# A change to a kernel

A Trainium2 kernel in raw Bass for eight cores. Each change is traced through the code before it is run; then its result is given, and at the end why.

## The inputs

From the reference program:

~~~python
kernel_name = 'mk_conv_preact_d1_conv_nhwc64_936563'
_drawn_inputs = setup_inputs
def setup_inputs(seed: int = 0):
    np.random.seed(seed)
    _w = jnp.asarray
    def _rec_inputs():
        import jax
        import jax.numpy as jnp
        _gk = jax.random.key(seed)
        x = -1.504e-05 + 0.9999 * jax.random.normal(jax.random.fold_in(_gk, 1), (1024, 64, 14, 64), jnp.float32)
        return x
    x = _rec_inputs()
    def _L0_conv_setup():
        import jax, jax.numpy as jnp
        import numpy as np
        EMB = 64
        SEQ = 14
        C = 64
        B = 1024
        LN_EPS = 1e-05
        key = jax.random.key(seed)
        ks = jax.random.split(key, 8)
        s = 1.0 / np.sqrt(EMB)
        return {'x': jax.random.normal(ks[0], (B, C, SEQ, EMB), dtype=jnp.float32), 'w_c': jax.random.normal(ks[1], (SEQ, SEQ), dtype=jnp.float32) * (1.0 / np.sqrt(SEQ)), 'Wq': jax.random.normal(ks[2], (EMB, EMB), dtype=jnp.float32) * s, 'bq': jax.random.normal(ks[3], (EMB,), dtype=jnp.float32) * 0.01, 'Wk': jax.random.normal(ks[4], (EMB, EMB), dtype=jnp.float32) * s, 'bk': jax.random.normal(ks[5], (EMB,), dtype=jnp.float32) * 0.01, 'Wv': jax.random.normal(ks[6], (EMB, EMB), dtype=jnp.float32) * s, 'bv': jax.random.normal(ks[7], (EMB,), dtype=jnp.float32) * 0.01, 'ln_g': jnp.ones((SEQ,), dtype=jnp.float32), 'ln_b': jnp.zeros((SEQ,), dtype=jnp.float32)}
    _L0_conv_all = _L0_conv_setup()
    _L0_conv_in = {k: v for k, v in _L0_conv_all.items() if k in ('w_c', 'Wq', 'bq', 'Wk', 'bk', 'Wv', 'bv', 'ln_g', 'ln_b', )}
    del _L0_conv_all
    return {
        "x": x,
        "L0_conv_w_c": _L0_conv_in["w_c"],
        "L0_conv_Wq": _L0_conv_in["Wq"],
        "L0_conv_bq": _L0_conv_in["bq"],
        "L0_conv_Wk": _L0_conv_in["Wk"],
        "L0_conv_bk": _L0_conv_in["bk"],
        "L0_conv_Wv": _L0_conv_in["Wv"],
        "L0_conv_bv": _L0_conv_in["bv"],
        "L0_conv_ln_g": _L0_conv_in["ln_g"],
        "L0_conv_ln_b": _L0_conv_in["ln_b"],
    }
def setup_inputs(seed=0):
    import zlib
    import numpy as np
    out = dict(_drawn_inputs(seed))
    spreads = {'L0_conv_ln_g': (1.0, 0.6), 'L0_conv_ln_b': (0.0, 2.0)}
    factors = {'L0_conv_bq': 57.636, 'L0_conv_bk': 64.0, 'L0_conv_bv': 5.651}
    for name, (base, spread) in spreads.items():
        noise = np.random.default_rng([zlib.crc32(name.encode()), seed]).standard_normal(out[name].shape)
        drawn = base * np.exp(spread * noise) if base else spread * noise
        out[name] = jnp.asarray(drawn.astype(out[name].dtype))
    for name, factor in factors.items():
        out[name] = (out[name] * factor).astype(out[name].dtype)
    return out
~~~

## The kernel

This version passes the check below. Lines that stand in the diff are not repeated here, as marked.

~~~python
from contextlib import ExitStack
import numpy as np
import concourse.bass as bass
from concourse import mybir
F32 = mybir.dt.float32
ALU = mybir.AluOpType
ACT = mybir.ActivationFunctionType
AX_X = mybir.AxisListType.X
CORES = 8
P = 128
QUAD = 32
PAIR = 2
# ... lines 13 to 39 stand in the diff
        def psum(name, shape):
            return ctx.enter_context(nc.psum_tensor(name, shape, F32))
        def sem(name):
            return ctx.enter_context(nc.semaphore(name))
# ... lines 44 to 50 stand in the diff
        half_all = part["half"].rearrange("p (n s) -> p n s", s=PAIR)
        minus_half = sb("minus_half", [P, GN_PAIRS])
# ... lines 53 to 62 stand in the diff
        gnsq = sb("gnsq", [P, GN_PAIRS])
        gvar = sb("gvar", [P, GN_PAIRS])
# ... lines 65 to 70 stand in the diff
        esum = sb("esum", [P, NB])
        cent = sb("cent", [P, NB, SEQ])
        cg = sb("cg", [P, NB, SEQ])
        sq = sb("sq", [P, NB, SEQ])
        ssum = sb("ssum", [P, NB])
        lve = sb("lve", [P, NB])
        lln = sb("lln", [P, NB])
        lrs0 = sb("lrs0", [P, NB])
        nw = [sb(f"nw{n}", [P, NB]) for n in range(3)]
        lrs = sb("lrs", [P, NB])
        t1 = sb("t1", [P, NB, SEQ])
        t2 = sb("t2", [P, NB, SEQ])
        tmax = sb("tmax", [P, NB])
        t3 = sb("t3", [P, NB, SEQ])
        ex = sb("ex", [P, NB, SEQ])
        den = sb("den", [P, NB])
        rden = sb("rden", [P, NB])
# ... lines 88 to 102 stand in the diff
        weights_mm = sem("weights_mm")
# ... lines 104 to 109 stand in the diff
        gm_mm = sem("gm_mm")
        gneg_ready = sem("gneg_ready")
        gnsq_ready = sem("gnsq_ready")
# ... lines 113 to 125 stand in the diff
        mix_mm = sem("mix_mm")
        esum_ready = sem("esum_ready")
        cent_ready = sem("cent_ready")
        cg_ready = sem("cg_ready")
        sq_ready = sem("sq_ready")
        ssum_ready = sem("ssum_ready")
        lve_ready = sem("lve_ready")
        lln_ready = sem("lln_ready")
        lrs0_ready = sem("lrs0_ready")
        nw_ready = sem("nw_ready")
        lrs_ready = sem("lrs_ready")
        t1_ready = sem("t1_ready")
        t2_ready = sem("t2_ready")
        tmax_ready = sem("tmax_ready")
        t3_ready = sem("t3_ready")
        ex_ready = sem("ex_ready")
        den_ready = sem("den_ready")
        rden_ready = sem("rden_ready")
        rdens_ready = sem("rdens_ready")
        att_ready = sem("att_ready")
        att_t_ready = sem("att_t_ready")
# ... lines 147 to 155 stand in the diff
                eng.wait_ge(semaphore, value)
        def has(q):
            return 0 <= q < NP
        def unit(u):
# ... lines 160 to 186 stand in the diff
        def _(pool):
            nc.gpsimd.memset(minus_half[:], -0.5).then_inc(cleared, 1)
# ... lines 189 to 199 stand in the diff
                k = q % B_SLOTS
                pool.wait_ge(gvar_ready, groups(q))
# ... lines 202 to 209 stand in the diff
                nc.gpsimd.tensor_tensor(t3[:], t2[:], tmax[:].unsqueeze(2).to_broadcast([P, NB, SEQ]),
                                        ALU.subtract).then_inc(t3_ready, 1)
            def centred_times_weight(u):
                pool.wait_ge(cent_ready, u + 1)
                after(pool, t1_ready, u)
                nc.gpsimd.tensor_tensor(cg[:], cent[:], g_all[:], ALU.mult).then_inc(cg_ready, 1)
            def normalise_attention(u):
                pool.wait_ge(rden_ready, u + 1)
                nc.gpsimd.tensor_tensor(rden_s[:], rden[:].unsqueeze(2).to_broadcast([P, NB, PAIR]), half_all,
                                        ALU.mult).then_inc(rdens_ready, 1)
                pool.wait_ge(rdens_ready, u + 1)
                after(pool, att_t_ready, u)
                nc.gpsimd.tensor_tensor(
                    att[:, :, 0:ROWS].rearrange("p n (s k) -> p n s k", s=PAIR),
                    ex[:].unsqueeze(2).to_broadcast([P, NB, PAIR, SEQ]),
                    rden_s[:].unsqueeze(3).to_broadcast([P, NB, PAIR, SEQ]),
                    ALU.mult).then_inc(att_ready, 1)
            def layer_norm(u):
                pool.wait_ge(lrs0_ready, u + 1)
                pool.wait_ge(lve_ready, u + 1)
                nc.gpsimd.tensor_tensor(nw[0][:], lrs0[:], lrs0[:], ALU.mult).then_inc(nw_ready, 1)
                pool.wait_ge(nw_ready, 3 * u + 1)
                nc.gpsimd.tensor_tensor(nw[1][:], nw[0][:], lve[:], ALU.mult).then_inc(nw_ready, 1)
                pool.wait_ge(nw_ready, 3 * u + 2)
                nc.gpsimd.tensor_tensor(nw[2][:], three[:], nw[1][:], ALU.subtract).then_inc(nw_ready, 1)
                pool.wait_ge(nw_ready, 3 * u + 3)
                nc.gpsimd.tensor_tensor(lrs[:], nw[2][:], lrs0[:], ALU.mult).then_inc(lrs_ready, 1)
                pool.wait_ge(cg_ready, u + 1)
                pool.wait_ge(lrs_ready, u + 1)
                nc.gpsimd.tensor_tensor(t1[:], cg[:], lrs[:].unsqueeze(2).to_broadcast([P, NB, SEQ]),
                                        ALU.mult).then_inc(t1_ready, 1)
                pool.wait_ge(t1_ready, u + 1)
                after(pool, t3_ready, u)
                nc.gpsimd.tensor_tensor(t2[:], t1[:], b_all[:], ALU.add).then_inc(t2_ready, 1)
# ... lines 244 to 255 stand in the diff
                    if unit(u):
                        layer_norm(u)
        @block.scalar
        def _(act):
            act.dma_start(const[:], consts).then_inc(const_loaded, DMA)
            nc.scalar.preload_act_table_set("natural_log_exp_and_others")
            act.wait_ge(cleared, CLEARED)
            def energies_out(q):
                act.wait_ge(e_mm, q + 1)
                after(act, mix_mm, (q // UNIT - 2) + 1)
                nc.scalar.activation(en[:, q // UNIT % 2, q % UNIT].rearrange("p n s k -> p (n s k)"),
# ... lines 267 to 288 stand in the diff
                act.wait_ge(aggr_ready, q + 1)
                after(act, gm_mm, groups(q - 2 * GN_PAIRS))
                m, n = q // GN_PAIRS % 2, q % GN_PAIRS
                nc.scalar.activation(mean_sq[:, m, n:n + 1], moments[:, m, n, 0:1],
                                     ACT.Square).then_inc(mean_sq_ready, 1)
            def squares(u):
                act.wait_ge(cent_ready, u + 1)
                after(act, ssum_ready, u)
                nc.scalar.activation(sq[:], cent[:], ACT.Square).then_inc(sq_ready, 1)
            def exponential(u):
                act.wait_ge(t3_ready, u + 1)
                after(act, att_ready, u)
                nc.scalar.activation(ex[:], t3[:], ACT.Exp).then_inc(ex_ready, 1)
            def first_rsqrt(u):
                act.wait_ge(ssum_ready, u + 1)
                nc.scalar.activation(lln[:], ssum[:], ACT.Ln, bias=ln_eps[:, 0:1],
                                     scale=1.0 / SEQ).then_inc(lln_ready, 1)
                after(act, nw_ready, 3 * u)
                nc.scalar.activation(lve[:], ssum[:], ACT.Identity, bias=ln_eps[:, 0:1],
                                     scale=1.0 / SEQ).then_inc(lve_ready, 1)
                act.wait_ge(lln_ready, u + 1)
                after(act, lrs_ready, u)
                nc.scalar.activation(lrs0[:], lln[:], ACT.Exp, scale=-0.5).then_inc(lrs0_ready, 1)
            for q in STEPS:
                u = q // UNIT - 1
                if has(q - 1):
                    energies_out(q - 1)
# ... lines 316 to 343 stand in the diff
                after(dve, mean_sq_ready, q - 2 * GN_PAIRS + 1)
                nc.vector.bn_aggr(moments[:, q // GN_PAIRS % 2, q % GN_PAIRS],
                                  stats[:, q % 2].rearrange("p j t -> p (j t)")).then_inc(aggr_ready, 1)
# ... lines 347 to 353 stand in the diff
                k = q % B_SLOTS
                dve.wait_ge(gneg_ready, groups(q))
                nc.vector.tensor_tensor(gnsq[:], group_moments[:, :, 0], gneg[:, k:k + GN_PAIRS],
                                        ALU.mult).then_inc(gnsq_ready, 1)
            def group_variance(q):
                dve.wait_ge(gnsq_ready, groups(q))
                after(dve, gve_ready, groups(q - GN_PAIRS))
# ... lines 361 to 377 stand in the diff
                nc.vector.reduce_sum(esum[:], mixed, AX_X).then_inc(esum_ready, 1)
            def centre(u):
                dve.wait_ge(esum_ready, u + 1)
                after(dve, cg_ready, u)
                after(dve, sq_ready, u)
                nc.vector.scalar_tensor_tensor(
                    out=cent[:], in0=esum[:].unsqueeze(2).to_broadcast([P, NB, SEQ]), scalar=-1.0 / SEQ,
                    in1=mixed, op0=ALU.mult, op1=ALU.add).then_inc(cent_ready, 1)
            def square_sums(u):
                dve.wait_ge(sq_ready, u + 1)
                after(dve, lrs0_ready, u)
                nc.vector.reduce_sum(ssum[:], sq[:], AX_X).then_inc(ssum_ready, 1)
            def maxima(u):
                dve.wait_ge(t2_ready, u + 1)
                nc.vector.reduce_max(tmax[:], t2[:], AX_X).then_inc(tmax_ready, 1)
            def denominators(u):
                dve.wait_ge(ex_ready, u + 1)
                nc.vector.reduce_sum(den[:], ex[:], AX_X).then_inc(den_ready, 1)
            def reciprocals(u):
                dve.wait_ge(den_ready, u + 1)
                after(dve, rdens_ready, u)
# ... lines 399 to 421 stand in the diff
                s = q + STATS_LEAD
# ... lines 423 to 458 stand in the diff
            for b in range(SETS):
                nc.tensor.matmul(ps_h[batch(b), 0, 0:EMB], part["wq"], part["wk"],
                                 start=True, stop=True).then_inc(weights_mm, 1)
                nc.tensor.matmul(ps_h[batch(b), 0, EMB:EMB + 1], part["wk"], part["bq"],
# ... lines 463 to 511 stand in the diff
                for s in range(PAIR):
                    m = nc.tensor.matmul(mixed, part[f"mix{s}"],
# ... lines 514 to 561 stand in the diff
        layout[name] = (at, rows, n)
        at += n
    return layout, at
def packed(w_c, Wq, bq, Wk, bk, Wv, bv, ln_g, ln_b, nb):
    seq, emb = w_c.shape[0], Wq.shape[0]
    layout, width = const_layout(seq, emb, nb)
    const = np.zeros((P, width), np.float32)
    def put(name, a):
        at, rows, n = layout[name]
        const[0:rows, at:at + n] = a
    row = np.arange(P)
    put("group", np.where(row[:, None] // GN_GROUP == row[None, :] // GN_GROUP, np.float32(1 / GN_GROUP), 0))
    for s in range(PAIR):
        mix = np.zeros((P, P), np.float32)
        for r in range(P // QUAD):
            at = slice(QUAD * r + seq * s, QUAD * r + seq * (s + 1))
# ... lines 578 to 583 stand in the diff
    put("bv", np.tile(bv, SETS)[:, None])
    put("ln_g", np.tile(ln_g, nb)[None, :])
    put("ln_b", np.tile(ln_b, nb)[None, :])
    half = np.stack([(row % QUAD) // seq == s for s in range(PAIR)], 1).astype(np.float32)
    put("half", np.tile(half, nb))
    return const
def kernel(x, L0_conv_w_c, L0_conv_Wq, L0_conv_bq, L0_conv_Wk, L0_conv_bk, L0_conv_Wv, L0_conv_bv,
           L0_conv_ln_g, L0_conv_ln_b):
    import concourse.bacc as bacc
    from concourse.bass_utils import run_bass_kernel_spmd
# ... lines 594 to 607 stand in the diff
    args.append(nc.dram_tensor("out_t", (pairs, P, C * SEQ), F32, kind="ExternalOutput").ap())
    conv_preact_kernel(nc, *args, SEQ, EMB)
    r = run_bass_kernel_spmd(nc, cores, core_ids=list(range(CORES)))
    out = np.stack([r.results[c]["out_t"] for c in range(CORES)])
    return np.ascontiguousarray(
        out.reshape(CORES, pairs, SETS, EMB, C, SEQ).transpose(0, 1, 2, 4, 5, 3)).reshape(B, C, SEQ, EMB)
~~~

## The check

Each version is built for the chip and then run in the instruction-level simulator with its race detector on. The run must end, and the outputs must be finite and agree with the reference within bounds. A version can fail by a data race, a semaphore race, a deadlock, NaN or inf, wrong values, a read of memory that it has not written, or a refusal by the build. The simulator fills memory that was never written with NaN and refuses most reads of bytes that still belong to an earlier tile. The race detector takes semaphore waits and drains, with what follows from them, as order. Queue order serves between TensorE's matmuls and transposes, except in the row-tile case below; on another engine it does not order a compute instruction's write after an earlier compute instruction's read, whatever the distance. It also counts as data races, when nothing orders them, two engines on one PSUM bank and 32-partition quadrant, reads included; two matmuls from different row tiles of one tiling mode into one bank and quadrant; and two Pool instructions in which different Q7 cores both read or both write the same 16 partitions, the cores being counted from each operand's start partition. A wait on an engine's compute instruction covers its earlier compute instructions. Most reads of SBUF or PSUM bytes last written under another tensor's name are refused, padding included.

## Change 1, to the kernel above

~~~diff
--- before.py
+++ after.py
@@ -13,27 +13,33 @@
 SETS = 2
 SIDES = 2
 UNIT = 2
-X_SLOTS = 14
+SIDE_BLOCKS = 8
+FOUR = 64
+X_SLOTS = 16
 V_SLOTS = 8
 W_SLOTS = 4
 RES_SLOTS = 4
 B_SLOTS = 16
-O_LAG = 3 * UNIT
-STATS_LEAD = 4
+BD_SLOTS = 2
+O_LAG = 7
+STATS_LEAD = 5
 GN_PAIRS = 2
 GN_GROUP = 2
 GN_EPS = 1e-5
 LN_EPS = 1e-5
 def conv_preact_kernel(nc, x_t, consts, out_t, SEQ, EMB):
     NP, _, COLS = x_t.shape
-    HALF = COLS // SIDES
+    GROUPS = COLS // FOUR
     ROWS = PAIR * SEQ
-    N = HALF // ROWS
+    DATA = 2 * ROWS
+    HALF = GROUPS // 2 * DATA
+    N = GROUPS
+    BLOCKS = SIDE_BLOCKS
     NB = UNIT * N
     NU = NP // UNIT
     SCALE = float(EMB) ** -0.5
-    assert NP % UNIT == 0 and NP % GN_PAIRS == 0 and X_SLOTS % GN_PAIRS == 0
-    assert SETS * EMB == P and ROWS <= QUAD and HALF <= 512 and N * EMB == 1024 and UNIT * N * SEQ <= 448
+    assert NP % UNIT == 0 and NP % GN_PAIRS == 0 and UNIT == GN_PAIRS and GROUPS == 2 * BLOCKS
+    assert SETS * EMB == P and ROWS <= QUAD and DATA <= FOUR and HALF <= 448 and UNIT * N * SEQ <= 448
     with ExitStack() as ctx:
         def sb(name, shape, dt=F32):
             return ctx.enter_context(nc.sbuf_tensor(name, shape, dt))
@@ -44,7 +50,7 @@
         layout, width = const_layout(SEQ, EMB, NB)
         const = sb("const", [P, width])
         part = {name: const[0:rows, at:at + n] for name, (at, rows, n) in layout.items()}
-        aw = sb("aw", [P, 2 * EMB])
+        aw = sb("aw", [P, P + EMB])
         w_col = sb("w_col", [P, 1])
         g_all = sb("g_all", [P, NB, SEQ])
         b_all = sb("b_all", [P, NB, SEQ])
@@ -53,10 +59,10 @@
         three = sb("three", [P, NB])
         ln_eps = sb("ln_eps", [P, 1])
         xt = sb("xt", [P, X_SLOTS, COLS])
-        res = sb("res", [P, RES_SLOTS, SIDES, HALF])
-        wts = sb("wts", [P, W_SLOTS, 2 * EMB])
-        ht = sb("ht", [P, SIDES, HALF])
-        vs = sb("vs", [P, V_SLOTS, N, EMB])
+        res = sb("res", [P, RES_SLOTS, 2 * HALF])
+        wts = sb("wts", [P, W_SLOTS, P + EMB])
+        hbd = sb("hbd", [P, 2, 2 * GROUPS, SETS, QUAD])
+        vs = sb("vs", [P, V_SLOTS, SETS, BLOCKS, EMB])
         stats = sb("stats", [P, 2, SIDES, 6])
         moments = sb("moments", [P, 2, GN_PAIRS, 2])
         mean_sq = sb("mean_sq", [P, 2, GN_PAIRS])
@@ -65,6 +71,7 @@
         gve = sb("gve", [P, GN_PAIRS])
         gneg = sb("gneg", [P, B_SLOTS])
         gscale = sb("gscale", [P, B_SLOTS])
+        gshift = sb("gshift", [P, B_SLOTS])
         h_bias = sb("h_bias", [P, B_SLOTS])
         o_bias = sb("o_bias", [P, B_SLOTS])
         en = sb("en", [P, 2, UNIT, N, PAIR, SEQ])
@@ -88,15 +95,18 @@
         rden_s = sb("rden_s", [P, NB, PAIR])
         att = sb("att", [P, NB, QUAD])
         att_t = sb("att_t", [P, 2, UNIT, N, QUAD])
+        att_bd = sb("att_bd", [P, BD_SLOTS, UNIT, SETS, 2, BLOCKS, QUAD])
         ps_h = psum("ps_h", [P, SIDES, 512])
-        ps_v = psum("ps_v", [P, N, EMB])
+        ps_v = psum("ps_v", [P, SETS, BLOCKS * EMB])
         ps_e = psum("ps_e", [P, 512])
         ps_m = psum("ps_m", [P, 512])
-        ps_o = psum("ps_o", [P, SIDES, 512])
+        ps_o = psum("ps_o", [P, 2, 512])
         mixed = ps_m[:, 0:NB * SEQ].rearrange("p (n k) -> p n k", k=SEQ)
         at_small = NB * SEQ
         group_moments = ps_m[:, at_small:at_small + 2 * GN_PAIRS].rearrange("p (n t) -> p n t", t=2)
-        bias_sums = ps_m[:, at_small + 2 * GN_PAIRS:at_small + 2 * GN_PAIRS + 2]
+        at_bias = at_small + 2 * GN_PAIRS
+        h_sums = ps_m[:, at_bias:at_bias + GN_PAIRS]
+        o_sums = ps_m[:, at_bias + GN_PAIRS:at_bias + 2 * GN_PAIRS]
         const_loaded = sem("const_loaded")
         cleared = sem("cleared")
         scaled = sem("scaled")
@@ -104,6 +114,7 @@
         weights_done = sem("weights_done")
         xt_loaded = [sem(f"xt_loaded{k}") for k in range(X_SLOTS)]
         stored = [sem(f"stored{k}") for k in range(RES_SLOTS)]
+        att_moved = [sem(f"att_moved{k}") for k in range(BD_SLOTS)]
         bn_ready = sem("bn_ready")
         aggr_ready = sem("aggr_ready")
         mean_sq_ready = sem("mean_sq_ready")
@@ -113,13 +124,14 @@
         gvar_ready = sem("gvar_ready")
         gve_ready = sem("gve_ready")
         gscale_ready = sem("gscale_ready")
+        gshift_ready = sem("gshift_ready")
         wts_ready = sem("wts_ready")
         bias_mm = sem("bias_mm")
         h_bias_ready = sem("h_bias_ready")
         o_bias_ready = sem("o_bias_ready")
         h_mm = sem("h_mm")
         v_mm = sem("v_mm")
-        ht_ready = sem("ht_ready")
+        hbd_ready = sem("hbd_ready")
         vs_ready = sem("vs_ready")
         e_mm = sem("e_mm")
         en_ready = sem("en_ready")
@@ -147,9 +159,9 @@
         o_mm = sem("o_mm")
         res_ready = sem("res_ready")
         DMA = 16
-        CLEARED = 7
-        WEIGHTS = 3
-        TILES = SETS * SIDES
+        CLEARED = 9
+        WEIGHTS = 2 + SETS
+        MOVES = 2 * SETS * 2
         block = ctx.enter_context(nc.Block())
         def after(eng, semaphore, value):
             if value > 0:
@@ -160,27 +172,46 @@
             return 0 <= u < NU
         def fills(q, slots=X_SLOTS):
             return (q // slots + 1) * DMA
+        def moves(u):
+            return (u // BD_SLOTS + 1) * MOVES * DMA
         def groups(q):
             return q // GN_PAIRS + 1
         def columns(q, at=0, n=COLS):
             return xt[:, q % X_SLOTS, at:at + n]
+        def data_columns(q, j):
+            return columns(q, j * COLS // 2, COLS // 2).rearrange("p (g w) -> p g w", w=FOUR)[:, :, 0:DATA]
         def batch(b):
             return slice(EMB * b, EMB * b + EMB)
-        def side(b):
-            return EMB * (SETS - 1 - b)
-        STEPS = range(-STATS_LEAD, NP + O_LAG + 1)
+        STEPS = range(-STATS_LEAD, NP + O_LAG)
         @block.sync
         def _(sp):
             def load(q):
                 sp.dma_start(columns(q), x_t[q]).then_inc(xt_loaded[q % X_SLOTS], DMA)
+            def store(q):
+                k = q % RES_SLOTS
+                sp.wait_ge(res_ready, 2 * (q + 1))
+                sp.dma_start(out_t[q], res[:, k]).then_inc(stored[k], DMA)
+            def move_attention(u):
+                k = u % BD_SLOTS
+                sp.wait_ge(att_t_ready, u + 1)
+                after(sp, o_mm, UNIT * (u - BD_SLOTS + 1))
+                for c in range(2):
+                    for b in range(SETS):
+                        for j in range(2):
+                            rows, to = FOUR * c + QUAD * b, FOUR * c + ROWS * j
+                            sp.dma_start(att_bd[to:to + ROWS, k, :, b, j],
+                                         att_t[rows:rows + ROWS, u % 2, :, BLOCKS * j:BLOCKS * (j + 1)]
+                                         ).then_inc(att_moved[k], DMA)
             for q in range(X_SLOTS):
                 load(q)
-            for o in range(NP):
-                sp.wait_ge(res_ready, o + 1)
-                k = o % RES_SLOTS
-                sp.dma_start(out_t[o], res[:, k].rearrange("p j c -> p (j c)")).then_inc(stored[k], DMA)
-                if has(o + X_SLOTS):
-                    load(o + X_SLOTS)
+            for q in STEPS:
+                o, u = q - O_LAG, (q - STATS_LEAD) // UNIT
+                if has(o):
+                    store(o)
+                    if has(o + X_SLOTS):
+                        load(o + X_SLOTS)
+                if q % UNIT == 1 and unit(u):
+                    move_attention(u)
             for k in range(RES_SLOTS):
                 sp.wait_ge(stored[k], len(range(k, NP, RES_SLOTS)) * DMA)
         @block.gpsimd
@@ -189,11 +220,14 @@
             nc.gpsimd.memset(three[:], 3.0).then_inc(cleared, 1)
             nc.gpsimd.memset(ln_eps[:], LN_EPS).then_inc(cleared, 1)
             nc.gpsimd.memset(att[:], 0.0).then_inc(cleared, 1)
+            nc.gpsimd.memset(aw[:], 0.0).then_inc(cleared, 1)
             pool.wait_ge(const_loaded, DMA)
             nc.gpsimd.tensor_scalar(g_all[:].rearrange("p n k -> p (n k)"), part["ln_g"], SCALE / 2, None,
                                     ALU.mult).then_inc(scaled, 1)
             nc.gpsimd.tensor_scalar(b_all[:].rearrange("p n k -> p (n k)"), part["ln_b"], SCALE, None,
                                     ALU.mult).then_inc(scaled, 1)
+            nc.gpsimd.memset(hbd[:], 0.0).then_inc(cleared, 1)
+            nc.gpsimd.memset(att_bd[:], 0.0).then_inc(cleared, 1)
             pool.wait_ge(scaled, 2)
             pool.wait_ge(cleared, CLEARED)
             def group_scale(q):
@@ -202,8 +236,12 @@
                 after(pool, gscale_ready, groups(q - GN_PAIRS))
                 nc.gpsimd.tensor_scalar(gve[:], gvar[:], 0.0, GN_EPS, ALU.max, ALU.add).then_inc(gve_ready, 1)
                 pool.wait_ge(gve_ready, groups(q))
+                after(pool, o_bias_ready, groups(q - B_SLOTS))
                 nc.gpsimd.tensor_tensor(gscale[:, k:k + GN_PAIRS], gve[:], minus_half[:],
                                         ALU.pow).then_inc(gscale_ready, 1)
+                pool.wait_ge(gscale_ready, groups(q))
+                nc.gpsimd.tensor_tensor(gshift[:, k:k + GN_PAIRS], gneg[:, k:k + GN_PAIRS], gscale[:, k:k + GN_PAIRS],
+                                        ALU.mult).then_inc(gshift_ready, 1)
             def softmax_shift(u):
                 pool.wait_ge(tmax_ready, u + 1)
                 after(pool, ex_ready, u)
@@ -244,12 +282,12 @@
             for q in STEPS:
                 u = q // UNIT - 1
                 if q % UNIT == 0:
+                    if has(q + 2):
+                        group_scale(q + 2)
                     if unit(u - 1):
                         softmax_shift(u - 1)
                     if unit(u):
                         centred_times_weight(u)
-                    if has(q + 2):
-                        group_scale(q + 2)
                 else:
                     if unit(u - 1):
                         normalise_attention(u - 1)
@@ -267,22 +305,27 @@
                                      ps_e[:, 0:HALF], ACT.Copy).then_inc(en_ready, 1)
             def h_out(q):
                 k = q % B_SLOTS
-                act.wait_ge(h_mm, TILES * (q + 1))
-                act.wait_ge(h_bias_ready, q + 1)
-                after(act, e_mm, q)
-                nc.scalar.activation(ht[:], ps_h[:, :, 0:HALF], ACT.Identity, bias=h_bias[:, k:k + 1],
-                                     scale=gscale[:, k:k + 1]).then_inc(ht_ready, 1)
+                act.wait_ge(h_mm, q + 1)
+                act.wait_ge(h_bias_ready, groups(q))
+                after(act, e_mm, q - 1)
+                for b in range(SETS):
+                    nc.scalar.activation(
+                        hbd[batch(b), q % 2, :, b, 0:ROWS].rearrange("p (y h) w -> p y h w", y=SIDES),
+                        ps_h[batch(b), :, 0:HALF].rearrange("p y (h w) -> p y h w", w=ROWS),
+                        ACT.Identity, bias=h_bias[batch(b), k:k + 1],
+                        scale=gscale[batch(b), k:k + 1]).then_inc(hbd_ready, 1)
             def v_out(q):
-                act.wait_ge(v_mm, TILES * (q + 1))
+                act.wait_ge(v_mm, SETS * (q + 1))
                 after(act, o_mm, q - V_SLOTS + 1)
-                nc.scalar.activation(vs[:, q % V_SLOTS], ps_v[:], ACT.Copy).then_inc(vs_ready, 1)
+                nc.scalar.activation(vs[:, q % V_SLOTS].rearrange("p b i e -> p b (i e)"), ps_v[:],
+                                     ACT.Copy).then_inc(vs_ready, 1)
             def scaled_weights(q):
                 k = q % B_SLOTS
                 act.wait_ge(gscale_ready, groups(q))
                 if q == 0:
                     act.wait_ge(weights_done, WEIGHTS)
-                after(act, v_mm, TILES * (q - W_SLOTS + 1))
-                after(act, h_mm, TILES * (q - W_SLOTS + 1))
+                after(act, v_mm, SETS * (q - W_SLOTS + 1))
+                after(act, h_mm, q - W_SLOTS + 1)
                 nc.scalar.activation(wts[:, q % W_SLOTS], aw[:], ACT.Copy,
                                      scale=gscale[:, k:k + 1]).then_inc(wts_ready, 1)
             def squared_mean(q):
@@ -316,28 +359,27 @@
                 if q % UNIT == 1 and unit(u):
                     first_rsqrt(u)
                 if has(q):
-                    h_out(q)
                     v_out(q)
-                if q % UNIT == 0:
-                    if unit(u):
-                        squares(u)
-                    if unit(u - 1):
-                        exponential(u - 1)
+                if q % UNIT == 0 and unit(u - 1):
+                    exponential(u - 1)
                 if has(q + 2):
                     scaled_weights(q + 2)
+                if q % UNIT == 0 and unit(u):
+                    squares(u)
+                if has(q + 1):
+                    h_out(q + 1)
                 if has(q + STATS_LEAD):
                     squared_mean(q + STATS_LEAD)
         @block.vector
         def _(dve):
-            nc.vector.memset(ps_e[:], 0.0).then_inc(cleared, 1)
             nc.vector.memset(ps_m[:], 0.0).then_inc(cleared, 1)
-            nc.vector.memset(ps_v[:], 0.0).then_inc(cleared, 1)
+            nc.vector.memset(ps_o[:], 0.0).then_inc(cleared, 1)
             def statistics(q, j):
                 k = q % X_SLOTS
                 if j == 0:
                     dve.wait_ge(xt_loaded[k], fills(q))
                     after(dve, aggr_ready, q - 1)
-                nc.vector.bn_stats(stats[:, q % 2, j], columns(q, HALF * j, HALF)).then_inc(bn_ready, 1)
+                nc.vector.bn_stats(stats[:, q % 2, j], data_columns(q, j)).then_inc(bn_ready, 1)
             def channel_variance(q):
                 dve.wait_ge(bn_ready, SIDES * (q + 1))
                 after(dve, gm_mm, groups(q - 2 * GN_PAIRS))
@@ -347,7 +389,7 @@
             def group_negated(q):
                 k = q % B_SLOTS
                 dve.wait_ge(gm_mm, groups(q))
-                after(dve, bias_mm, 2 * TILES * (q - B_SLOTS + GN_PAIRS))
+                after(dve, gshift_ready, groups(q - B_SLOTS))
                 nc.vector.tensor_scalar(gneg[:, k:k + GN_PAIRS], group_moments[:, :, 0], -1.0, None,
                                         ALU.mult).then_inc(gneg_ready, 1)
             def group_square(q):
@@ -361,17 +403,16 @@
                 nc.vector.tensor_tensor(gvar[:], group_moments[:, :, 1], gnsq[:], ALU.add).then_inc(gvar_ready, 1)
             def biases(q):
                 k = q % B_SLOTS
-                dve.wait_ge(bias_mm, 2 * TILES * (q + 1))
-                if q % UNIT == 1 and unit(q // UNIT - 1):
-                    dve.wait_ge(mix_mm, q // UNIT)
-                if q % GN_PAIRS == 1 and has(q + 1):
-                    dve.wait_ge(gm_mm, groups(q + 1))
+                dve.wait_ge(bias_mm, groups(q))
+                if unit(q // UNIT - 2):
+                    dve.wait_ge(mix_mm, q // UNIT - 1)
                 dve.wait_ge(gscale_ready, groups(q))
-                after(dve, ht_ready, q - B_SLOTS + 1)
-                after(dve, res_ready, q - B_SLOTS + 1)
-                nc.vector.tensor_scalar(h_bias[:, k:k + 1], bias_sums[:, 0:1], w_col[:, 0:1],
-                                        gscale[:, k:k + 1], ALU.add, ALU.mult).then_inc(h_bias_ready, 1)
-                nc.vector.tensor_scalar(o_bias[:, k:k + 1], bias_sums[:, 1:2], part["bv"], None,
+                after(dve, hbd_ready, SETS * (q - B_SLOTS + GN_PAIRS))
+                after(dve, res_ready, 2 * (q - B_SLOTS + GN_PAIRS))
+                nc.vector.scalar_tensor_tensor(out=h_bias[:, k:k + GN_PAIRS], in0=h_sums, scalar=w_col[:, 0:1],
+                                               in1=gscale[:, k:k + GN_PAIRS], op0=ALU.add,
+                                               op1=ALU.mult).then_inc(h_bias_ready, 1)
+                nc.vector.tensor_scalar(o_bias[:, k:k + GN_PAIRS], o_sums, part["bv"], None,
                                         ALU.add).then_inc(o_bias_ready, 1)
             def row_sums(u):
                 dve.wait_ge(mix_mm, u + 1)
@@ -399,23 +440,27 @@
                 nc.vector.reciprocal(rden[:], den[:]).then_inc(rden_ready, 1)
             def transpose_attention(u):
                 dve.wait_ge(att_ready, u + 1)
-                after(dve, o_mm, UNIT * (u - 1))
+                if unit(u - 2):
+                    dve.wait_ge(att_moved[u % BD_SLOTS], moves(u - 2))
                 nc.vector.transpose(att_t[:, u % 2].rearrange("p u n c -> p (u n c)"),
                                     att[:].rearrange("p n c -> p (n c)")).then_inc(att_t_ready, 1)
             def result(q):
                 k = q % B_SLOTS
                 dve.wait_ge(o_mm, q + 1)
-                dve.wait_ge(o_bias_ready, q + 1)
                 after(dve, stored[q % RES_SLOTS], fills(q - RES_SLOTS, RES_SLOTS))
-                nc.vector.scalar_tensor_tensor(
-                    out=res[:, q % RES_SLOTS], in0=ps_o[:, :, 0:HALF], scalar=o_bias[:, k:k + 1],
-                    in1=columns(q).rearrange("p (j c) -> p j c", j=SIDES),
-                    op0=ALU.add, op1=ALU.add).then_inc(res_ready, 1)
+                for c in range(2):
+                    nc.vector.scalar_tensor_tensor(
+                        out=res[:, q % RES_SLOTS].rearrange("p (i c w) -> p i c w", c=2, w=DATA)[:, :, c],
+                        in0=ps_o[:, c, 0:HALF].rearrange("p (i w) -> p i w", w=DATA), scalar=o_bias[:, k:k + 1],
+                        in1=columns(q).rearrange("p (i c w) -> p i c w", c=2, w=FOUR)[:, :, c, 0:DATA],
+                        op0=ALU.add, op1=ALU.add).then_inc(res_ready, 1)
             def product_of_weights():
                 dve.wait_ge(const_loaded, DMA)
-                nc.vector.tensor_copy(aw[:, EMB:2 * EMB], part["wv"]).then_inc(weights_done, 1)
+                dve.wait_ge(cleared, CLEARED)
+                nc.vector.tensor_copy(aw[:, P:P + EMB], part["wv"]).then_inc(weights_done, 1)
                 dve.wait_ge(weights_mm, 2 * SETS)
-                nc.vector.tensor_copy(aw[:, 0:EMB], ps_h[:, 0, 0:EMB]).then_inc(weights_done, 1)
+                for b in range(SETS):
+                    nc.vector.tensor_copy(aw[batch(b), batch(b)], ps_h[batch(b), 0, 0:EMB]).then_inc(weights_done, 1)
                 nc.vector.tensor_copy(w_col[:], ps_h[:, 0, EMB:EMB + 1]).then_inc(weights_done, 1)
             for q in STEPS:
                 u = q // UNIT - 1
@@ -423,36 +468,40 @@
                 even = q % UNIT == 0
                 if q == -2:
                     product_of_weights()
-                if even and unit(u):
-                    row_sums(u)
-                if even and has(q + 2):
-                    group_negated(q + 2)
                 if even and unit(u - 1):
                     maxima(u - 1)
                 if not even and unit(u - 1):
                     denominators(u - 1)
-                if even and has(q + 2):
-                    group_square(q + 2)
-                if even and unit(u):
-                    centre(u)
-                if even and has(q + 2):
-                    group_variance(q + 2)
                 if has(s):
                     statistics(s, 0)
                 if not even and unit(u - 1):
                     reciprocals(u - 1)
-                if has(q + 1):
-                    biases(q + 1)
-                if has(s):
-                    statistics(s, 1)
-                if even and unit(u):
-                    square_sums(u)
                 if has(q - O_LAG):
                     result(q - O_LAG)
                 if has(s):
-                    channel_variance(s)
-                if not even and unit(u - 1):
-                    transpose_attention(u - 1)
+                    statistics(s, 1)
+                if even:
+                    if unit(u):
+                        row_sums(u)
+                    if has(s):
+                        channel_variance(s)
+                    if unit(u):
+                        centre(u)
+                    if has(q + 2):
+                        biases(q + 2)
+                    if unit(u):
+                        square_sums(u)
+                else:
+                    if has(q + 3):
+                        group_negated(q + 3)
+                    if has(s):
+                        channel_variance(s)
+                    if has(q + 3):
+                        group_square(q + 3)
+                    if unit(u - 1):
+                        transpose_attention(u - 1)
+                    if has(q + 3):
+                        group_variance(q + 3)
         @block.tensor
         def _(pe):
             pe.wait_ge(const_loaded, DMA)
@@ -463,49 +512,46 @@
                                  start=True, stop=True).then_inc(weights_mm, 1)
             pe.wait_ge(weights_done, WEIGHTS)
             pe.wait_ge(cleared, CLEARED)
-            def projections(q):
-                w = q % W_SLOTS
+            def v_rows(q):
                 pe.wait_ge(wts_ready, q + 1)
                 pe.wait_ge(xt_loaded[q % X_SLOTS], fills(q))
-                after(pe, ht_ready, q)
                 after(pe, vs_ready, q)
-                for j in range(SIDES):
-                    for d in range(0, EMB, QUAD):
+                for i in range(BLOCKS):
+                    for b in range(SETS):
+                        v = nc.tensor.matmul(ps_v[:, b, i * EMB:(i + 1) * EMB],
+                                             columns(q, 2 * i * FOUR, 2 * FOUR)[batch(b)],
+                                             wts[batch(b), q % W_SLOTS, P:P + EMB], start=True, stop=True)
+                        if i == BLOCKS - 1:
+                            v.then_inc(v_mm, 1)
+            def outputs(q):
+                u = q // UNIT
+                pe.wait_ge(att_moved[u % BD_SLOTS], moves(u))
+                pe.wait_ge(vs_ready, q + 1)
+                after(pe, res_ready, 2 * q)
+                for i in range(BLOCKS):
+                    for c in range(2):
                         for b in range(SETS):
-                            lo = EMB * b + d
-                            h = nc.tensor.matmul(ps_h[lo:lo + QUAD, j, 0:HALF], wts[batch(b), w, d:d + QUAD],
-                                                 columns(q, j * HALF, HALF)[batch(b)], start=True, stop=True)
-                            if j == SIDES - 1:
-                                h.then_inc(h_mm, 1)
-                for n in range(N):
-                    for r in range(SIDES):
-                        for b in range(SETS):
-                            lo = side(b) + QUAD * r
-                            v = nc.tensor.matmul(ps_v[lo:lo + ROWS, n],
-                                                 columns(q, r * HALF + n * ROWS, ROWS)[batch(b)],
-                                                 wts[batch(b), w, EMB:2 * EMB], start=True, stop=True)
-                            if n == N - 1:
-                                v.then_inc(v_mm, 1)
-            def bias_products(q):
-                w, k = q % W_SLOTS, q % B_SLOTS
-                pe.wait_ge(wts_ready, q + 1)
-                pe.wait_ge(gneg_ready, groups(q))
-                after(pe, o_bias_ready, q)
-                after(pe, cent_ready, (q - 1) // UNIT - (1 if (q - 1) % UNIT == 0 else 0))
-                for t in range(2):
-                    for d in range(0, EMB, QUAD):
-                        for b in range(SETS):
-                            lo, at = EMB * b + d, EMB * t + d
-                            nc.tensor.matmul(bias_sums[lo:lo + QUAD, t:t + 1], wts[batch(b), w, at:at + QUAD],
-                                             gneg[batch(b), k:k + 1], start=True, stop=True).then_inc(bias_mm, 1)
+                            rows = slice(FOUR * c, FOUR * c + DATA)
+                            o = nc.tensor.matmul(ps_o[batch(b), c, i * DATA:(i + 1) * DATA],
+                                                 vs[rows, q % V_SLOTS, b, i],
+                                                 att_bd[rows, u % BD_SLOTS, q % UNIT, b, :, i, 0:ROWS],
+                                                 start=True, stop=True)
+                o.then_inc(o_mm, 1)
             def group_means(q):
                 m = q // GN_PAIRS % 2
                 pe.wait_ge(mean_sq_ready, q + GN_PAIRS)
                 after(pe, gvar_ready, groups(q - GN_PAIRS))
-                after(pe, o_bias_ready, q - 2)
+                after(pe, o_bias_ready, groups(q - GN_PAIRS))
+                after(pe, cent_ready, q // UNIT - 2)
                 nc.tensor.matmul(group_moments, part["group"], moments[:, m], start=True, stop=False)
                 nc.tensor.matmul(group_moments[:, :, 1], part["group"], mean_sq[:, m],
                                  start=False, stop=True).then_inc(gm_mm, 1)
+            def bias_products(q):
+                k = q % B_SLOTS
+                pe.wait_ge(gshift_ready, groups(q))
+                nc.tensor.matmul(h_sums, aw[:, 0:P], gshift[:, k:k + GN_PAIRS], start=True, stop=True)
+                nc.tensor.matmul(o_sums, part["wv_bd"], gshift[:, k:k + GN_PAIRS], start=True,
+                                 stop=True).then_inc(bias_mm, 1)
             def mixing(u):
                 pe.wait_ge(en_ready, UNIT * (u + 1))
                 after(pe, cent_ready, u)
@@ -514,48 +560,44 @@
                                          en[:, u % 2, :, :, s].rearrange("p u n k -> p (u n) k"),
                                          start=s == 0, stop=s == PAIR - 1)
                 m.then_inc(mix_mm, 1)
-            def outputs(q):
-                pe.wait_ge(att_t_ready, q // UNIT + 1)
-                pe.wait_ge(vs_ready, q + 1)
-                after(pe, res_ready, q)
-                for n in range(N):
-                    for r in range(SIDES):
-                        for b in range(SETS):
-                            lo = side(b) + QUAD * r
-                            rows = slice(lo, lo + ROWS)
-                            o = nc.tensor.matmul(ps_o[batch(b), r, n * ROWS:(n + 1) * ROWS],
-                                                 vs[rows, q % V_SLOTS, n],
-                                                 att_t[rows, q // UNIT % 2, q % UNIT, n, 0:ROWS],
-                                                 start=True, stop=True)
-                o.then_inc(o_mm, 1)
+            def h_columns(q):
+                pe.wait_ge(wts_ready, q + 1)
+                pe.wait_ge(xt_loaded[q % X_SLOTS], fills(q))
+                after(pe, hbd_ready, SETS * q)
+                for j in range(SIDES):
+                    h = nc.tensor.matmul(ps_h[:, j, 0:HALF], wts[:, q % W_SLOTS, 0:P], data_columns(q, j),
+                                         start=True, stop=True)
+                h.then_inc(h_mm, 1)
             def energies(q):
-                pe.wait_ge(ht_ready, q + 1)
+                pe.wait_ge(hbd_ready, SETS * (q + 1))
                 after(pe, en_ready, q)
-                for n in range(N):
-                    for r in range(SIDES):
-                        for b in range(SETS):
-                            lo = side(b) + QUAD * r
-                            e = nc.tensor.matmul(ps_e[lo:lo + ROWS, n * ROWS:(n + 1) * ROWS],
-                                                 ht[batch(b), r, n * ROWS:(n + 1) * ROWS],
-                                                 columns(q, r * HALF + n * ROWS, ROWS)[batch(b)],
-                                                 start=True, stop=True)
+                for j in range(2):
+                    for i in range(BLOCKS):
+                        for c in range(2):
+                            g, m = 2 * i + c, BLOCKS * j + i
+                            e = nc.tensor.matmul(ps_e[FOUR * c:FOUR * (c + 1), m * ROWS:(m + 1) * ROWS],
+                                                 hbd[:, q % 2, 2 * g + j].rearrange("p b w -> p (b w)"),
+                                                 columns(q, g * FOUR + j * ROWS, ROWS), start=True, stop=True)
                 e.then_inc(e_mm, 1)
             for q in STEPS:
                 u = q // UNIT - 1
                 if has(q):
-                    projections(q)
-                if has(q + 1):
-                    bias_products(q + 1)
-                if q % GN_PAIRS == 0 and has(q + 2):
-                    group_means(q + 2)
+                    v_rows(q)
+                if has(q - O_LAG):
+                    outputs(q - O_LAG)
+                if q % UNIT == 1 and has(q + 3):
+                    group_means(q + 3)
+                if q % UNIT == 0 and has(q + 2):
+                    bias_products(q + 2)
                 if q % UNIT == 0 and unit(u):
                     mixing(u)
-                if has(q - O_LAG):
-                    outputs(q - O_LAG)
+                if has(q + 1):
+                    h_columns(q + 1)
                 if has(q):
                     energies(q)
 def const_layout(seq, emb, nb):
-    widths = {"group": (P, P), "mix0": (P, P), "mix1": (P, P), "wv": (P, emb), "wq": (emb, emb), "wk": (emb, emb),
+    widths = {"group": (P, P), "mix0": (P, P), "mix1": (P, P), "wv": (P, emb), "wv_bd": (P, P), "wq": (emb, emb),
+              "wk": (emb, emb),
               "bq": (emb, 1), "bv": (P, 1), "ln_g": (P, nb * seq), "ln_b": (P, nb * seq), "half": (P, nb * PAIR)}
     at, layout = 0, {}
     for name, (rows, n) in widths.items():
@@ -578,6 +620,7 @@
             mix[at, at] = w_c.T
         put(f"mix{s}", mix)
     put("wv", np.tile(Wv.T, (SETS, 1)))
+    put("wv_bd", np.kron(np.eye(SETS, dtype=np.float32), Wv.T))
     put("wq", Wq)
     put("wk", Wk)
     put("bq", bq[:, None])
@@ -594,14 +637,16 @@
     B, C, SEQ, EMB = x.shape
     share = B // CORES
     pairs, slots = share // SETS, C // (SIDES * PAIR)
+    data = 2 * PAIR * SEQ
     x = np.asarray(x).reshape(CORES, pairs, SETS, C, SEQ, EMB)
     consts = packed(*(np.asarray(a) for a in (
         L0_conv_w_c, L0_conv_Wq, L0_conv_bq, L0_conv_Wk, L0_conv_bk, L0_conv_Wv, L0_conv_bv,
         L0_conv_ln_g, L0_conv_ln_b)), UNIT * slots)
     cores = []
     for c in range(CORES):
-        turned = x[c].transpose(0, 1, 4, 2, 3).reshape(pairs, SETS * EMB, C * SEQ)
-        cores.append({"in_x_t": np.ascontiguousarray(turned), "in_consts": consts})
+        turned = np.zeros((pairs, SETS * EMB, C * SEQ // data, FOUR), np.float32)
+        turned[..., 0:data] = x[c].transpose(0, 1, 4, 2, 3).reshape(pairs, SETS * EMB, C * SEQ // data, data)
+        cores.append({"in_x_t": turned.reshape(pairs, SETS * EMB, -1), "in_consts": consts})
     nc = bacc.Bacc("TRN2", target_bir_lowering=False, num_devices=CORES)
     args = [nc.dram_tensor(name, a.shape, mybir.dt.from_np(a.dtype), kind="ExternalInput").ap()
             for name, a in cores[0].items()]
~~~

### Trace

1. The diff, hunk by hunk.
- Constants: `X_SLOTS` 16, `BD_SLOTS` 2, `O_LAG` 7, `STATS_LEAD` 5; the column geometry becomes groups of 64 with 56 data columns.
- Buffers: `aw`, `wts` widen to 192; `ht` becomes `hbd`; `vs`, `res` change shape; `gshift`, `att_bd` are new; `ps_v` changes shape; `bias_sums` splits into `h_sums`, `o_sums`.
- Semaphores: `att_moved`, `gshift_ready`, `hbd_ready` are new; `CLEARED` 9, `WEIGHTS` 4, `MOVES` 8; `STEPS` changes.
- SP: `store`, `move_attention`, a loop over `STEPS`.
- Pool: memsets of `aw`, `hbd`, `att_bd`; `gshift` added to `group_scale`, which moves forward.
- ACT: `h_out` in two halves into `hbd`; counts of `v_out`, `scaled_weights`; step order.
- DVE: memsets of `ps_m`, `ps_o`; `bn_stats` over 3-D columns; paired `biases`; `result` in two parts; weight copies; the loop reordered, with the group statistics on odd steps.
- PE: `v_rows`, `outputs`, `group_means`, `bias_products`, `h_columns`, `energies` rewritten and reordered.
- Host: `wv_bd` added, x padded.

2. Shapes. Host: pairs 64, 896/56 = 16 groups of 64, so COLS is 1024. `GROUPS` 16, `DATA` 56, `HALF` 8 × 56 = 448, `NB` 32, `NU` 32. The asserts hold: 16 == 2 × 8, 448 ≤ 448, 2 × 16 × 14 = 448. `STEPS` is -5..70; the last `result` is q - 7 = 63.

3. Space. PSUM: `ps_h` 2, `ps_v` 2, `ps_e` 1, `ps_m` 1, `ps_o` 2, eight banks in all. The bias columns end at 448 + 4 + 4 = 456. The large SBUF items in bytes: `xt` 65536, `vs` 32768, `hbd` 16384, `att_bd` 16384, `res` 14336, seven 1792-byte tiles 12544, `att_t` 8192, `en` 7168, const 6664, `att` 4096, `g_all` and `b_all` 3584, `wts` 3072. That is 190728, and the small tiles add a few KiB, against about 208 KiB usable (212992). It fits with more than 10 KiB to spare.

4. Is `CLEARED` = 9 reachable? Pool clears `minus_half`, `three`, `ln_eps`, `att`, `aw`, `hbd`, `att_bd`: 7. DVE clears `ps_m`, `ps_o`: 2. The sum is 9, and the only wait ahead of any of them is Pool's on `const_loaded`, a DMA. Reached.

5. `WEIGHTS` = 2 + 2 = 4: one copy of `wv`, two diagonal blocks of `aw`, one `w_col`. The count agrees. All four increments are inside `product_of_weights`, on DVE. Where is that called relative to the first thing DVE needs from PE? The call is `if q == -2: product_of_weights()`.

6. DVE by hand.
- q = -5: -5 % 2 is 1, so odd. s = 0: `statistics(0, 0)`, `statistics(0, 1)`. In the odd branch `has(q + 3)` is has(-2), false. `channel_variance(0)` runs: `bn_ready` 2 is met by its own queue, and its `after` guards have values not above 0.
- q = -4: even. s = 1: statistics; `has(q + 2)` is has(-2), false; `channel_variance(1)`. The `aggr_ready` guard has value 0.
- q = -3: odd. s = 2: `statistics(2, 0)` needs `aggr_ready` 1, met. `result` has has(-10), false. `statistics(2, 1)` runs. Then the odd branch: `if has(q + 3): group_negated(q + 3)` is has(0), true.

`group_negated(0)` begins `dve.wait_ge(gm_mm, groups(q))`, that is `gm_mm` ≥ 1. DVE has not reached q = -2, so `weights_done` is 0.

7. Who raises `gm_mm`? Only `group_means` on PE: `.then_inc(gm_mm, 1)`. PE's stream runs the start-up products (`weights_mm` reaches 4), then `pe.wait_ge(weights_done, WEIGHTS)`, and only then the loop over `STEPS`. Its first `group_means(0)` is at q = -3, by `q % UNIT == 1 and has(q + 3)`. So PE cannot raise `gm_mm` until `weights_done` is 4.

8. Can anything else break the circle? `weights_done` is incremented only in `product_of_weights`, and the DVE loop as printed has that one call, at q == -2, after q = -3 in the same queue. ScalarE and VectorE queues are strict FIFO by the Trainium skill's PSUM page, so the later copies do not overtake the waiting instruction. In the old code the first group statistics were `if even and has(q + 2)`, first true at q = -2, behind `product_of_weights()` in that step. The new `has(q + 3)` on odd steps moved them one step earlier and left the call where it was. DVE waits for PE and PE waits for DVE.

9. Could an earlier fault be met? Before this point ACT runs `squared_mean(0)` at q = -5 (`has(q + STATS_LEAD)`) and `squared_mean(1)` at q = -4, fed by `aggr_ready`. ACT's `scaled_weights(0)` at q = -2 waits for `gscale_ready`, which needs `gvar_ready`, behind the blocked DVE step. Pool at q = -2 sits in `group_scale(0)` on `gvar_ready`. SP issues 16 loads into distinct slots, then waits in `store(0)` or `move_attention(0)`. None of these write a shared byte unordered: `aw` is cleared by Pool and DVE copies only after `cleared`.

10. Build legality of the new operands. `bn_stats` takes `data_columns(q, j)`, [128, 8, 56], 448 elements in a strided pattern; the Trainium skill does not say whether that operand must be two-dimensional, so a small chance of refusal remains. `h_out` uses [64, 2, 16, 28] on both sides, starting at partitions 0 and 64. `energies` loads 64 stationary columns and writes partitions 64c, a 32-aligned start.

11. Remaining places, briefly.
- `v_rows`: row tile b writes bank b of `ps_v`, so two row tiles do not share a bank.
- `outputs`: row tile c writes bank c of `ps_o`, likewise separate.
- `att_moved`: 8 DMAs × 16 = 128 per unit, `moves(u)` counts 128 per reuse, and unit u + 2 is held by `o_mm` ≥ 2(u + 1), after PE's own wait for unit u. The count closes.
- `att_t`: DVE waits `moves(u - 2)` before rewriting the slot. Closed.
- `hbd`: slot q % 2 is rewritten after `e_mm` ≥ q - 1, that is energies of q - 2. Closed.

12. Weighing. The circle of steps 6 to 8 does not depend on timing: DVE at q = -3 waits for `gm_mm` ≥ 1, and PE ahead of its loop waits for `weights_done` ≥ 4, which DVE would supply at q = -2. It comes before any output. The only rival is a refusal of the 3-D `bn_stats` operand, which nothing printed supports. The forecast is a deadlock at start-up.

Verdict before the run: it deadlocks (chance of passing: 2 in 100).

### Result

The version deadlocked.

~~~text
DeadlockException: Deadlock detected!
simulate(): machine quiescent with 13 timeline(s) still parked — deadlock:
  Core 0: PE waits for DVE, DVE waits for PE.
  Core 0: PE is stuck at I-5028 (EventSemaphore, just before kernel.py:546): weights_done (Sem104) is 0 and must be >= 4. DVE I-3227 (TensorCopy, kernel.py:460) would add 1, but comes 5 instructions after I-3218, where DVE is stuck; 3 more instructions would add to it.
  Core 0: DVE is stuck at I-3218 (TensorScalarPtr, kernel.py:393): gm_mm (Sem130) is 0 and must be >= 1. PE I-5030 (Matmult, kernel.py:547) would add 1, but comes 2 instructions after I-5028, where PE is stuck; 31 more instructions would add to it.
  Core 0: ACT is stuck at I-1665 (Activation, kernel
~~~

## Trying a fix

Steps 6 to 8 found this circle: PE's I-5028 waits for `weights_done` ≥ 4, at 0, while DVE's I-3218 waits for `gm_mm` ≥ 1, ahead of copy I-3227. `product_of_weights()` must precede `group_negated(0)`; the message is cut at ACT.

~~~diff
--- before.py
+++ after.py
@@ -467,5 +467,5 @@
                 s = q + STATS_LEAD
                 even = q % UNIT == 0
-                if q == -2:
+                if q == -3:
                     product_of_weights()
                 if even and unit(u - 1):
~~~

At q = -3 the call now comes first. It needs only `const_loaded`, `cleared` 9 and `weights_mm` 4, all supplied before PE's wait; `weights_done` then reaches 4 and PE raises `gm_mm`. No count or space changes. The later waits around `att_moved`, `hbd_ready` and the `ps_m` users recount cleanly. The remaining risk is a fault in the rewritten layout that the deadlock hid, such as the values of `bn_stats` over strided columns. Chance of passing: 86 in 100.

The patched version passed the check.

The run confirms that the order before `group_negated(0)` was the fault and that no further one stops this version, `bn_stats` values included; it was not run on a chip. Moving the call from q = -2 to q = -3 cures the circle. It adds no wait and keeps the earlier group statistics and the rest of the change. The printed code shows no other place with the same slip.

## Why change 1 failed

A one-time set-up call that another engine awaits before its own loop must stand in its queue ahead of every wait on that loop. The rule comes from the code's waits and from in-order queues; the Trainium skill's PSUM page calls VectorE's strict FIFO. A chip would hang too: the two semaphore waits are unsatisfiable there as well (not run).

The trace in hindsight. The forecast was right, and steps 6 to 8 decided it.

One detail of step 9 is false. ACT does not reach `scaled_weights(0)` at q = -2: at q = -3 it runs `squared_mean(2)`, whose `act.wait_ge(aggr_ready, q + 1)` needs `aggr_ready` ≥ 3, and DVE's `channel_variance(2)` stands behind the blocked `group_negated(0)` in the same odd branch. The forecast does not rest on this detail.

Step 10 left open whether `bn_stats` takes a three-dimensional operand. The failing run settles it as far as the build goes, since the simulator ran the program; the patched version keeps the operand and passes with correct values. The closures of step 11 lie beyond the stop, so the failing run does not test them. The patched version leaves those lines unchanged and does test them, in the simulator only.

To carry over. When a change moves a step earlier in a software-pipelined loop, list the one-time set-up calls placed at a fixed step of that loop, and check that none which another engine awaits before its own loop now comes after a moved wait that only that engine's loop can satisfy, directly or through other engines.
